# A change to a kernel

A Trainium2 kernel in Tile. Each change is traced through the code before it is run; then its result is given, and at the end why.

## The inputs

From the reference program:

~~~python
kernel_name = 'mk_gps_d2_gnn_r16_b4cb25'
~~~

The reference program's inputs, by name, type and shape:

~~~text
x: float32 [6250, 256]
src: int32 [106250]
dst: int32 [106250]
L0_gnn_W: float32 [256, 8, 32]
L0_gnn_att_src: float32 [8, 32]
L0_gnn_att_dst: float32 [8, 32]
L0_gnn_bias: float32 [256]
L0_mix_Wqkv: float32 [768, 256]
L0_mix_ln1_g: float32 [256]
L0_mix_ln1_b: float32 [256]
L0_mix_W1: float32 [256, 256]
L0_mix_b1: float32 [256]
L0_mix_W2: float32 [256, 256]
L0_mix_b2: float32 [256]
L0_mix_ln2_g: float32 [256]
L0_mix_ln2_b: float32 [256]
L0_ffn_router_w: float32 [8, 256]
L0_ffn_w1: float32 [8, 256, 256]
L0_ffn_b1: float32 [8, 256]
L0_ffn_w2: float32 [8, 256, 256]
L0_ffn_b2: float32 [8, 256]
L1_gnn_W1: float32 [4, 64, 256]
L1_gnn_a1: float32 [4, 128]
L1_gnn_W2: float32 [256, 256]
L1_gnn_a2: float32 [512]
L1_mix_W_qkv: float32 [256, 768]
L1_mix_b_qkv: float32 [768]
L1_mix_W_out: float32 [256, 256]
L1_mix_b_out: float32 [256]
L1_ffn_W1: float32 [256, 1024]
L1_ffn_b1: float32 [1024]
L1_ffn_Wg: float32 [1024, 8]
L1_ffn_bg: float32 [8]
L1_ffn_Wd: float32 [8, 1024, 256]
L1_ffn_bd: float32 [8, 256]
~~~

## The kernel

This version passes the check below. Parts that the changes do not touch are left out, as marked.

~~~python
import math
from contextlib import ExitStack
import concourse.bass as bass
import concourse.tile as tile
from concourse import mybir
from concourse._compat import with_exitstack
from concourse.masks import make_identity
F32 = mybir.dt.float32
F32R = mybir.dt.float32r
BF = mybir.dt.bfloat16
I32 = mybir.dt.int32
AF = mybir.ActivationFunctionType
ALU = mybir.AluOpType
AX = mybir.AxisListType
PSUM = bass.MemoryType.PSUM
DRAM = bass.MemoryType.DRAM
P = 128
N = 6250
D = 256
E = 106250
NB = 49
NP = NB * P
BL = N - (NB - 1) * P
NT = 18
NPC = 3
NH = NT // NPC
CAP = NT * P
# ... lines 28 to 40 stand in the diff
def ap_of(ap, offset, dims):
# ... lines 42 to 67 stand in the diff
def gps_kernel(ctx, tc, I, out, dbg=None):
    nc = tc.nc
    V, S_, G, TE, SP = nc.vector, nc.scalar, nc.gpsimd, nc.tensor, nc.sync
    dram = ctx.enter_context(tc.tile_pool(name="dram", bufs=1, space=DRAM))
    const = ctx.enter_context(tc.tile_pool(name="const", bufs=1))
    ps = ctx.enter_context(tc.tile_pool(name="ps", bufs=1, space=PSUM))
    def bank(tag):
        return ps.tile([P, 512], F32, tag=tag, bufs={"agg": 2, "at": 2, "sm": 1, "mm": 3}[tag], name=tag)
    ident = const.tile([P, P], F32, name="ident")
    make_identity(nc, ident)
    iota_row = const.tile([P, P], F32, name="iota_row")
    iota_col = const.tile([P, 1], F32, name="iota_col")
    ones = const.tile([P, P], F32, name="ones")
    V.memset(ones[:], 1.0)
# ... lines 82 to 87 stand in the diff
    rel = const.tile([P, NB, NT], BF, name="rel")
    iota_bf = const.tile([P, P], BF, name="iota_bf")
    rfm = const.tile([P, NB, NT], BF, name="rfm")
    rbm = const.tile([P, NB, NT], BF, name="rbm")
    fm = const.tile([P, NB, NT], BF, name="fm")
    lm = const.tile([P, NB, NT], BF, name="lm")
    adp0 = const.tile([P, NB, 24], BF, name="adp0")
    adp1 = const.tile([P, NB, 12], BF, name="adp1")
    adp2 = const.tile([P, NB, 3], BF, name="adp2")
    mv0 = const.tile([P, NB, 2], F32, name="mv0")
    rs0 = const.tile([P, NB], F32, name="rs0")
    nm0 = const.tile([P, NB], F32, name="nm0")
    relT = dram.tile([NB, NT, P], BF, name="relT")
    rmask = dram.tile([2, NB, P], F32, name="rmask")
    dcopy = dram.tile([P, EC], I32, name="dcopy")
    table0 = dram.tile([2 * NP, TW], F32, name="table0")
    table1 = dram.tile([2 * NP, TW], F32, name="table1")
# ... lines 105 to 126 stand in the diff
    def mm3(o, ah, al, bh, bl, start, stop):
        TE.matmul(o, ah, bh, start=start, stop=False)
        TE.matmul(o, ah, bl, start=False, stop=False)
        TE.matmul(o, al, bh, start=False, stop=stop)
    def stats(mv, x, n):
        st = sp.tile([P, CM, 6], F32, tag="bnst", bufs=2, name="bnst")
        for j in range(n):
            V.bn_stats(out=st[:, j, :], in_=x[:, j, :])
            V.bn_aggr(out=mv[:, j, :], in_=st[:, j, :])
    def rstd_of(r, nm, mv):
        S_.activation(r, mv[:, :, 1], AF.Sqrt, bias=eps5[:])
        V.reciprocal(r, r)
        V.scalar_tensor_tensor(nm, mv[:, :, 0], -1.0, r, op0=ALU.mult, op1=ALU.mult)
    def normed(o, x, r, nm, n):
        for j in range(n):
            S_.activation(o[:, j, :], x[:, j, :], AF.Identity, bias=nm[:, j:j + 1], scale=r[:, j:j + 1])
    def layernorm(o, x, n):
        mv = sp.tile([P, CM, 2], F32, tag="mv", bufs=2, name="mv")
# ... lines 145 to 148 left out
    def bcast_row(pool, name, src, width, q=None):
# ... lines 150 to 156 left out
    def kd(ap):
        return ap.rearrange("(k p) n -> p k n", p=P)
    def load_kd(pool, name, src, n, tag=None):
        t = pool.tile([P, 2, n], F32, tag=tag or name, name=name)
        SP.dma_start(t[:], kd(src))
        return t
    def split_w(pool, name, t, n):
        hi = pool.tile([P, 2, n], F32R, tag=name + "h", bufs=1, name=name + "h")
        lo = pool.tile([P, 2, n], F32R, tag=name + "l", bufs=1, name=name + "l")
# ... lines 166 to 172 left out
    def transp(pool, name, xt, n, bufs=1, w=None):
        w = w or (CW if n > 1 else P)
        hi = pool.tile([P, 2, w], F32R, tag=name + "h", bufs=bufs, name=name + "h")
        lo = pool.tile([P, 2, w], F32R, tag=name + "l", bufs=bufs, name=name + "l")
        for k in range(2):
            pt_ = bank("mm")
            for j in range(n):
                TE.transpose(pt_[:, j * P:(j + 1) * P], xt[:, j, k * P:(k + 1) * P], ident[:])
            split(hi[:, k, :n * P], lo[:, k, :n * P], pt_[:, :n * P])
        return hi, lo
    def rows_of(ap, b0, n):
        return ap[b0 * P:(b0 + n) * P, :].rearrange("(j p) f -> p j f", p=P)
    def load_nodes(t, src, b0, n):
        if b0 + n == NB and src is I["x"]:
            V.memset(t[:, n - 1, :], 0.0)
            SP.dma_start(t[:BL, n - 1, :], src[(NB - 1) * P:N, :])
            n -= 1
        if n:
# ... lines 191 to 197 stand in the diff
        l = t_("lg")
        m = t_("lm1", 1)
        V.tensor_reduce(out=m, in_=pl, axis=AX.X, op=ALU.max)
        V.tensor_tensor(out=l, in0=pl, in1=m.to_broadcast(sh), op=ALU.subtract)
        S_.activation(l, l, AF.Exp)
        s = t_("ls", 1)
        V.tensor_reduce(out=s, in_=l, axis=AX.X, op=ALU.add)
# ... lines 205 to 233 stand in the diff
        G.iota(ir[:], pattern=[[1, P]], base=0, channel_multiplier=0)
        V.tensor_copy(iota_row[:], ir[:])
        V.tensor_copy(iota_bf[:], ir[:])
# ... lines 237 to 242 stand in the diff
        SP.dma_start(dcopy[:], ap_of(dst_p, 1, [[EC, P], [1, EC]]))
        d0f = pp.tile([P, 1], F32, name="d0f")
        V.tensor_copy(d0f[:], d0[:])
        thr = pp.tile([P, P], F32, name="thr")
        V.tensor_scalar(thr[:], iota_row[:], float(P), None, op0=ALU.mult)
# ... lines 248 to 256 left out
        G.indirect_dma_start(out=drow[:], out_offset=None, in_=dcopy[:],
                             in_offset=bass.IndirectOffsetOnAxis(ap=qi[:, 0:1], axis=0))
# ... lines 259 to 263 left out
        V.tensor_reduce(out=cnt[:], in_=drf[:], axis=AX.X, op=ALU.add)
        ptr = pp.tile([P, 1], F32, name="ptr")
        V.scalar_tensor_tensor(ptr[:], q[:], float(EC), cnt[:], op0=ALU.mult, op1=ALU.add)
        pt_ = bank("sm")
# ... lines 268 to 286 left out
        end = pp.tile([P, NB], F32, name="end")
# ... lines 288 to 322 left out
    GB = 7
# ... lines 324 to 328 left out
        node = pp.tile([P, GB], F32, tag="node", bufs=2, name="node")
# ... lines 330 to 332 left out
        V.tensor_tensor(out=srcx[:, bs, :], in0=srcr[:, bs, :], in1=kp.to_broadcast([P, GB, NT]), op=ALU.mult)
        x_ = pp.tile([P, GB], F32, tag="x_", bufs=2, name="x_")
        V.scalar_tensor_tensor(x_[:], ov[:], float(NP), on[:], op0=ALU.mult, op1=ALU.add)
        V.tensor_tensor(out=srcx[:, bs, 0], in0=srcx[:, bs, 0], in1=x_[:], op=ALU.add)
        df = pp.tile([P, GB, NT + 2], F32, tag="df", bufs=1, name="df")
        V.tensor_tensor(out=df[:], in0=dsth[:, bs, :], in1=kp.to_broadcast([P, GB, NT + 2]), op=ALU.mult)
        V.tensor_tensor(out=df[:], in0=df[:], in1=ov[:, :, None].to_broadcast([P, GB, NT + 2]), op=ALU.subtract)
# ... lines 340 to 343 left out
        cur = df[:, :, 1:NT + 1]
# ... lines 345 to 399 left out
        V.tensor_reduce(out=ad, in_=pad[:, :NT * 3 * H].rearrange("p (t k h) -> p h t k", t=NT, k=3),
                        axis=AX.X, op=ALU.add)
# ... lines 402 to 404 left out
        sh = [P, H, NT]
# ... lines 406 to 410 left out
        V.scalar_tensor_tensor(e, e, slope, e, op0=ALU.mult, op1=ALU.max)
# ... lines 412 to 425 left out
        V.tensor_tensor_scan(f2, rf2, e2, NEG, op0=ALU.add, op1=ALU.max)
# ... lines 427 to 438 left out
        V.tensor_tensor(out=f, in0=f, in1=bk, op=ALU.max)
        V.tensor_tensor(out=bk, in0=fm[:, b:b + 1, :].to_broadcast(sh),
                        in1=pb[:, 0:H, None].to_broadcast(sh), op=ALU.add)
        V.tensor_tensor(out=f, in0=f, in1=bk, op=ALU.max)
        V.tensor_tensor(out=bk, in0=lm[:, b:b + 1, :].to_broadcast(sh),
                        in1=pb[:, H:2 * H, None].to_broadcast(sh), op=ALU.add)
        V.tensor_tensor(out=f, in0=f, in1=bk, op=ALU.max)
# ... lines 446 to 457 left out
        hs = slice(h * NH, (h + 1) * NH)
        s = gp.tile([P, NH, P], F32, tag="s", bufs=3, name="s")
        V.tensor_tensor(out=s[:], in0=iota_bf[:, None, :].to_broadcast([P, NH, P]),
                        in1=rel[:, b, hs, None].to_broadcast([P, NH, P]), op=ALU.is_equal)
# ... lines 462 to 471 left out
    def put_ad(adp, b, pst, c0, H):
        t = sp.tile([P, 8], F32, tag="adr", bufs=2, name="adr")[:, :H]
        V.tensor_copy(adp[:, b, 0:H], pst[:, c0:c0 + H])
        V.tensor_sub(t, pst[:, c0:c0 + H], adp[:, b, 0:H])
        V.tensor_copy(adp[:, b, H:2 * H], t)
        V.tensor_sub(t, t, adp[:, b, H:2 * H])
        V.tensor_copy(adp[:, b, 2 * H:3 * H], t)
    def overfull(table, adp, H, slope, den):
        with tc.tile_pool(name="ov", bufs=1) as op:
            def t_(tag, w, dt=F32):
                return op.tile([P, w], dt, tag=tag, name=tag)
# ... lines 483 to 556 left out
    def attention(table, adp, H, slope, done, filler, budget):
        rows = {b: gat_gather(table, b) for b in range(AHEAD)}
        pes = {0: gat_exp(0, H, slope, rows[0], gat_pre(adp, 0, H))}
        for b in range(NB):
            part = budget(b) / (NPC + 1)
            if b + AHEAD < NB:
                rows[b + AHEAD] = gat_gather(table, b + AHEAD)
            filler.run(part)
            if b + 1 < NB:
                pes[b + 1] = gat_exp(b + 1, H, slope, rows[b + 1], gat_pre(adp, b + 1, H))
            pa = bank("agg")
            pe = pes.pop(b)
            r = rows.pop(b)
            for h in range(NPC):
                gat_piece(b, h, H, r[h], pe, pa)
                filler.run(part)
            done(b, pa)
    fl = Filler()
# ... lines 575 to 582 left out
    wt = pro.tile([P, 2, 272], F32, tag="wld", bufs=1, name="wt")
# ... lines 584 to 591 left out
        wt = pro.tile([P, 2, 272], F32, tag="wld", bufs=1, name="wkv")
# ... lines 593 to 603 left out
    for ci in range(NC):
        b0, n = chunks[ci]
        normed(xs[:, b0:b0 + n], xs[:, b0:b0 + n], rs0[:, b0:b0 + n], nm0[:, b0:b0 + n], n)
        xh, xl = transp(pro, "pxt", xs[:, b0:b0 + n], n, 2)
# ... lines 608 to 614 left out
            ht = pro.tile([P, 264], F32, tag="ht", bufs=2, name="ht")
# ... lines 616 to 643 left out
    with tc.tile_pool(name="w0", bufs=1, reuse_waits="tile") as wp, \
            tc.tile_pool(name="g0", bufs=1, reuse_waits="tile") as gp:
        tw_cm = tc.tile_pool(name="tw0", bufs=2, reuse_waits="tile")
        tw = tw_cm.__enter__()
        qh, ql = split_w(wp, "q", load_kd(tw, "wq", I["L0_mix_WqT"], D, "wld")[:], D)
        m1h, m1l = split_w(wp, "m1", load_kd(tw, "wm1", I["L0_mix_W1T"], D, "wld")[:], D)
        m2 = load_kd(wp, "wm2", I["L0_mix_W2T"], D)
# ... lines 651 to 653 left out
        be1 = bcast_row(wp, "be1", I["L0_mix_ln1_b"], D)
        g2 = bcast_row(wp, "g2", I["L0_mix_ln2_g"], D)
# ... lines 656 to 672 stand in the diff
        fold(tw, wt[:, :, 260:264], wt, bcast_row(tw, "att_d", I["L1_gnn_a1d"], D), 4)
        z1h, z1l = split_w(wp, "z1", wt[:, :, :264], 264)
        tw_cm.__exit__(None, None, None)
        dp_cm = tc.tile_pool(name="d0", bufs=1, reuse_waits="tile")
        dp = dp_cm.__enter__()
        accs = {}
        def mix0(ci):
            b0, n = chunks[ci]
            nt = n * P
            x = dp.tile([P, CM, D], F32, tag="cx", bufs=3, name="cx")
            accs[ci] = x
            load_nodes(x, I["x"], b0, n)
            xn = dp.tile([P, CM, D], F32, tag="cxn", name="cxn")
# ... lines 686 to 694 left out
                ex = dp.tile([P, CW], F32, tag="he", bufs=2, name="exq")
# ... lines 696 to 728 left out
            for j in range(n):
                py = bank("mm")
                for k in range(2):
                    TE.matmul(py[:, :D], hm[:, k, j * P:(j + 1) * P], m2[:, k, :], start=(k == 0), stop=(k == 1))
                V.tensor_add(u[:, j, :], u[:, j, :], py[:, :D])
                yield .9
            layernorm(u, u, n)
            V.tensor_mul(u[:, :n], u[:, :n], bc(g2, n))
            V.tensor_add(u[:, :n], u[:, :n], bc(be2, n))
# ... lines 738 to 744 stand in the diff
            V.tensor_scalar(rd[:], pa[:, D:D + 8], 1e-16, None, op0=ALU.add)
            V.reciprocal(rd[:], rd[:])
            t = dp.tile([P, D], F32, tag="gt", bufs=2, name="gt")
            V.tensor_tensor(out=t[:].rearrange("p (h d) -> p h d", h=8),
                            in0=pa[:, :D].rearrange("p (h d) -> p h d", h=8),
                            in1=rd[:, :, None].to_broadcast([P, 8, 32]), op=ALU.mult)
# ... lines 751 to 829 stand in the diff
    with tc.tile_pool(name="w1", bufs=1, reuse_waits="tile") as wp, \
            tc.tile_pool(name="g1", bufs=1, reuse_waits="tile") as gp:
        tw_cm = tc.tile_pool(name="tw1", bufs=2, reuse_waits="tile")
        tw = tw_cm.__enter__()
        wt = tw.tile([P, 2, 272], F32, tag="wld", bufs=1, name="wt2")
        SP.dma_start(wt[:, :, :D], kd(I["L1_gnn_W2T"]))
# ... lines 836 to 853 left out
        V.tensor_reduce(out=mb[:, 0:1], in_=bk[:], axis=AX.X, op=ALU.add)
# ... lines 855 to 857 left out
        V.tensor_reduce(out=mb[:, 1:2], in_=bq_r[:], axis=AX.X, op=ALU.add)
# ... lines 859 to 877 left out
        po = bank("mm")
# ... lines 879 to 883 left out
        dp = dp_cm.__enter__()
# ... lines 885 to 890 left out
            x = dp.tile([P, CM, D], F32, tag="cx", bufs=2, name="cx1")
            SP.dma_start(x[:, :n], rows_of(xmid, b0, n))
            xn = dp.tile([P, CM, D], F32, tag="cxn", bufs=1, name="cxn1")
# ... lines 894 to 1020 left out
        for ci in range(NC):
            fl.add(mix1(ci))
        attention(table1, adp1, 4, 0.01, gat1_done, fl, lambda b: 9.0)
        fl.drain()
# ... lines 1025 to 1027 left out
    with tc.tile_pool(name="w2", bufs=1, reuse_waits="tile") as wp, \
            tc.tile_pool(name="g2", bufs=1, reuse_waits="tile") as gp:
        dp_cm = tc.tile_pool(name="d2", bufs=1, reuse_waits="tile")
        dp = dp_cm.__enter__()
        f1h = wp.tile([P, 2, 1024], F32R, name="f1h")
        f1l = wp.tile([P, 2, 1024], F32R, name="f1l")
        for q_ in range(4):
            t = dp.tile([P, 2, D], F32, tag="hf", name="fwl")
            SP.dma_start(t[:], kd(I["L1_ffn_W1"])[:, :, q_ * D:(q_ + 1) * D])
            split(f1h[:, :, q_ * D:(q_ + 1) * D], f1l[:, :, q_ * D:(q_ + 1) * D], t[:])
        fb1 = col_vec(wp, "fb1", I["L1_ffn_b1"], 8)
# ... lines 1039 to 1070 stand in the diff
            acc = accs[ci]
            rd = sp.tile([P, 8], F32, tag="rd", bufs=2, name="rd2")
            V.tensor_scalar(rd[:, :1], pa[:, 257:258], 1e-30, None, op0=ALU.max)
# ... lines 1074 to 1081 stand in the diff
            for m in range(8):
                ph_ = bank("mm")
                ms = slice(m * P, (m + 1) * P)
                for k in range(2):
                    mm3(ph_[:, :nt], f1h[:, k, ms], f1l[:, k, ms], xh[:, k, :nt], xl[:, k, :nt], k == 0, k == 1)
                S_.activation(h[:, m, :nt], ph_[:, :nt], AF.Gelu, bias=fb1[:, m:m + 1])
                yield .33 * nt / P
        def gate(ci):
# ... lines 1090 to 1217 stand in the diff
                    yield 3.6 if i < n - 1 else -3.6
# ... lines 1219 to 1232 stand in the diff
        dp_cm.__exit__(None, None, None)
def layout(a):
# ... lines 1235 to 1241 left out
    src, dst = a["src"], a["dst"]
# ... lines 1243 to 1271 left out
~~~

## The check

Each version is built for the chip and then run in the instruction-level simulator with its race detector on. The run must end, and the outputs must be finite and agree with the reference within bounds. A version can fail by a data race, a semaphore race, a deadlock, NaN or inf, wrong values, a read of memory that it has not written, or a refusal by the build. The simulator fills memory that was never written with NaN and refuses most reads of bytes that still belong to an earlier tile. Tile gives a tile its slot at its first write; tiles of one tag take their slots in the order in which the code first writes them, while other ready work may be reordered; a deadlock over slots is found when the kernel is built.

## Change 1, to the kernel above

~~~diff
--- before.py
+++ after.py
@@ -28,13 +28,12 @@
 TW = 264
 MT = 7 * P
 EC = 831
-CH = [3] * 15 + [2] * 2
+CM = 2
+CW = CM * P
+SC0 = [16, 14, 10, 6, 3]
 SC = [20, 16, 13]
-SCM = max(SC)
-CM = max(CH)
-CW = CM * P
-FM = 2
-FW = FM * P
+SCM = max(SC0 + SC)
+TM = max(2 * max(SC0), max(SC)) + 7
 NEG = -1e30
 PAD_DST = 1 << 20
 AHEAD = 2
@@ -42,26 +41,27 @@
     return bass.AP(tensor=ap.tensor, offset=ap.offset + offset, ap=[list(d) for d in dims])
 class Filler:
     def __init__(self):
-        self.q = []
-        self.first = []
-        self.free = True
-    def add(self, gen):
-        self.q.append(gen)
-    def add_first(self, gen):
-        self.first.append(gen)
+        self.first, self.rest, self.cur = [], [], None
+    def add(self, gen, first=False):
+        (self.first if first else self.rest).append(gen)
     def run(self, budget):
-        while budget > 0 and (self.q or self.first):
-            if self.first and self.free:
-                for cost in self.first.pop(0):
-                    budget -= abs(cost)
+        while budget > 0:
+            if self.cur is None:
+                for q in (self.first, self.rest):
+                    if q:
+                        self.cur = q.pop(0)
+                        break
+                else:
+                    return
+            try:
+                cost = next(self.cur)
+            except StopIteration:
+                self.cur = None
                 continue
-            try:
-                cost = next(self.q[0])
-                self.free = cost < 0
-                budget -= abs(cost)
-            except StopIteration:
-                self.q.pop(0)
-                self.free = True
+            budget -= abs(cost)
+            if cost < 0:
+                self.rest.insert(0, self.cur)
+                self.cur = None
     def drain(self):
         self.run(1e30)
 @with_exitstack
@@ -82,6 +82,14 @@
     eps5 = const.tile([P, 1], F32, name="eps5")
     V.memset(eps5[:], 1e-5)
     tie = const.tile([P, 8], F32, name="tie")
+    tri = const.tile([P, P], BF, name="tri")
+    onesb = const.tile([P, P], BF, name="onesb")
+    V.memset(onesb[:], 1.0)
+    ntile = const.tile([P, TM], F32, name="ntile")
+    nsh = const.tile([P, 8, SCM], F32, name="nsh")
+    V.memset(nsh[:], 1.0)
+    V.memset(nsh[:, :, 0:1], 0.0)
+    pw = const.tile([P, NB, 2], F32, name="pw")
     srcx = const.tile([P, NB, NT], I32, name="srcx")
     nov = const.tile([P, 1], I32, name="nov")
     keep = const.tile([P, NB], F32, name="keep")
@@ -105,22 +113,21 @@
     meta = dram.tile([MT, 4], I32, name="meta")
     xmid = dram.tile([NP, D], F32, name="xmid")
     xmix = dram.tile([NP, D], F32, name="xmix")
+    xn0 = [dram.tile([n * P, D], F32, name=f"xn0_{i}") for i, n in enumerate(SC0)]
+    yb0 = [dram.tile([(2 * n + 7) * P, D], F32, name=f"yb0_{i}") for i, n in enumerate(SC0)]
+    xr0 = dram.tile([NP, D], F32, name="xr0")
     xn3 = [dram.tile([n * P, D], F32, name=f"xn3_{i}") for i, n in enumerate(SC)]
     xres = dram.tile([NP, D], F32, name="xres")
     ybuf = [dram.tile([(n + 7) * P, D], F32, name=f"ybuf_{i}") for i, n in enumerate(SC)]
     sp = ctx.enter_context(tc.tile_pool(name="sp", bufs=2))
-    chunks = []
-    for n in CH:
-        chunks.append((sum(CH[:len(chunks)]), n))
-    NC = len(CH)
-    sc0 = [sum(SC[:i]) for i in range(len(SC))]
-    chunks2 = []
-    for b0, n in zip(sc0, SC):
-        while n:
-            m = min(FM, n)
-            chunks2.append((b0, m))
-            b0 += m
-            n -= m
+    def cut(sizes):
+        starts = [sum(sizes[:i]) for i in range(len(sizes))]
+        return starts, [(b0 + i, min(CM, n - i)) for b0, n in zip(starts, sizes) for i in range(0, n, CM)]
+    sc00, chunks = cut(SC0)
+    sc0, chunks2 = cut(SC)
+    NC = len(chunks)
+    def at(starts, b):
+        return max(i for i in range(len(starts)) if starts[i] <= b)
     def split(hi, lo, src):
         S_.activation(hi, src, AF.Copy)
         V.tensor_sub(lo, src, hi.bitcast(F32))
@@ -191,7 +198,7 @@
             SP.dma_start(t[:, :n], rows_of(src, b0, n))
     def bc(v, n):
         return v[:, None, :].to_broadcast([P, n, D])
-    def top(c, pl, n, ntop):
+    def top(pl, n, masks, ws):
         sh = [P, n, 8]
         def t_(tag, w=8):
             return sp.tile([P, CM, w], F32, tag=tag, bufs=2, name=tag)[:, :n, :]
@@ -205,29 +212,105 @@
         V.reciprocal(s, s)
         V.tensor_tensor(out=l, in0=l, in1=s.to_broadcast(sh), op=ALU.mult)
         tb = tie[:, None, :].to_broadcast(sh)
-        tot = None
-        for i in range(ntop):
-            V.tensor_reduce(out=m, in_=l, axis=AX.X, op=ALU.max)
+        for i, (mk, w) in enumerate(zip(masks, ws)):
+            V.tensor_reduce(out=w, in_=l, axis=AX.X, op=ALU.max)
             k = t_("lk")
-            V.tensor_tensor(out=k, in0=l, in1=m.to_broadcast(sh), op=ALU.is_equal)
+            V.tensor_tensor(out=k, in0=l, in1=w.to_broadcast(sh), op=ALU.is_equal)
             V.tensor_tensor(out=k, in0=k, in1=tb, op=ALU.mult)
             f = t_("lf", 1)
             V.tensor_reduce(out=f, in_=k, axis=AX.X, op=ALU.max)
-            V.tensor_tensor(out=k, in0=k, in1=f.to_broadcast(sh), op=ALU.is_equal)
-            if i == 0:
-                V.tensor_tensor(out=c, in0=k, in1=m.to_broadcast(sh), op=ALU.mult)
-                if ntop > 1:
-                    tot = t_("ltot", 1)
-                    V.tensor_copy(tot, m)
-                    V.scalar_tensor_tensor(l, k, -2.0, l, op0=ALU.mult, op1=ALU.add)
-            else:
-                V.tensor_add(tot, tot, m)
-                V.tensor_tensor(out=k, in0=k, in1=m.to_broadcast(sh), op=ALU.mult)
-                V.tensor_add(c, c, k)
-        if ntop > 1:
-            V.tensor_scalar(tot, tot, 1e-12, None, op0=ALU.max)
-            V.reciprocal(tot, tot)
-            V.tensor_tensor(out=c, in0=c, in1=tot.to_broadcast(sh), op=ALU.mult)
+            V.tensor_tensor(out=mk, in0=k, in1=f.to_broadcast(sh), op=ALU.is_equal)
+            if i + 1 < len(masks):
+                V.scalar_tensor_tensor(l, mk, -2.0, l, op0=ALU.mult, op1=ALU.add)
+    def route(dp, masks, nb, stride):
+        K = len(masks)
+        T = K * nb + 7
+        def t_(tag, shape, dt=F32, bufs=1):
+            return dp.tile(shape, dt, tag="r" + tag, bufs=bufs, name="r" + tag)
+        mk = masks[0][:, :nb, :]
+        if K > 1:
+            mk = t_("mk", [P, SCM, 8], BF)[:, :nb, :]
+            V.tensor_add(mk, masks[0][:, :nb, :], masks[1][:, :nb, :])
+        mf = mk.rearrange("p b e -> p (b e)")
+        pw_ = bank("sm")
+        pt_ = pw_[:, 256:]
+        TE.matmul(pw_[:, :nb * 8], tri[:], mf, start=True, stop=True)
+        TE.matmul(pt_[:, :nb * 8], onesb[:], mf, start=True, stop=True)
+        tot = t_("tot", [P, 8, SCM])
+        V.tensor_copy(tot[:, :, :nb], pt_[:, :nb * 8].rearrange("p (b e) -> p e b", e=8))
+        if nb < SCM:
+            V.memset(tot[:, :, nb:], 0.0)
+        inc = t_("inc", [P, 8, SCM])
+        V.tensor_tensor_scan(inc[:].rearrange("p e b -> p (e b)"), nsh[:].rearrange("p e b -> p (e b)"),
+                             tot[:].rearrange("p e b -> p (e b)"), 0.0, op0=ALU.mult, op1=ALU.add)
+        cti = t_("cti", [P, 8], I32)
+        V.tensor_scalar(cti[:], inc[:, :, SCM - 1], 127.0, None, op0=ALU.add)
+        V.tensor_scalar(cti[:], cti[:], 7, None, op0=ALU.arith_shift_right)
+        ct = t_("ct", [P, 8])
+        V.tensor_copy(ct[:], cti[:])
+        end = t_("end", [P, 8])
+        V.tensor_tensor_scan(end[:], ones[:, :8], ct[:], 0.0, op0=ALU.mult, op1=ALU.add)
+        st = t_("st", [P, 8])
+        V.tensor_sub(st[:], end[:], ct[:])
+        V.tensor_scalar(st[:], st[:], float(P), None, op0=ALU.mult)
+        V.tensor_sub(inc[:], inc[:], tot[:])
+        V.tensor_tensor(out=inc[:], in0=inc[:], in1=st[:, :, None].to_broadcast([P, 8, SCM]), op=ALU.add)
+        V.tensor_tensor(out=inc[:, :, :nb], in0=inc[:, :, :nb],
+                        in1=pw_[:, :nb * 8].rearrange("p (b e) -> p e b", e=8), op=ALU.add)
+        slot = t_("slot", [P, K, SCM])
+        for i in range(K):
+            V.tensor_tensor(out=tot[:, :, :nb], in0=inc[:, :, :nb],
+                            in1=masks[i][:, :nb, :].rearrange("p b e -> p e b"), op=ALU.mult)
+            V.tensor_reduce(out=slot[:, i, :nb], in_=tot[:, :, :nb].rearrange("p e b -> p b e"), axis=AX.X, op=ALU.add)
+        sli = t_("sli", [P, K, SCM], I32, 2)
+        V.tensor_copy(sli[:, :, :nb], slot[:, :, :nb])
+        ki = t_("ki", [P, K, SCM], I32)
+        V.tensor_scalar(ki[:, :, :nb], sli[:, :, :nb], 7, None, op0=ALU.arith_shift_right)
+        kf = t_("kf", [P, K, SCM])
+        V.tensor_copy(kf[:, :, :nb], ki[:, :, :nb])
+        V.scalar_tensor_tensor(slot[:, :, :nb], kf[:, :, :nb], -float(P), slot[:, :, :nb], op0=ALU.mult, op1=ALU.add)
+        te = t_("te", [P, TM, 7], BF)
+        V.tensor_tensor(out=te[:, :T], in0=ntile[:, :T, None].to_broadcast([P, T, 7]),
+                        in1=end[:, None, :7].to_broadcast([P, T, 7]), op=ALU.is_ge)
+        tf = t_("tf", [P, TM])
+        V.tensor_reduce(out=tf[:, :T], in_=te[:, :T], axis=AX.X, op=ALU.add)
+        ti = t_("ti", [P, TM], I32, 2)
+        V.tensor_scalar(ti[:, :T], tf[:, :T], float(stride), None, op0=ALU.mult)
+        sel = t_("sel", [8, TM], F32R, 2)
+        V.tensor_scalar(sel[:, :T], tf[:8, :T], iota_col[:8, 0:1], None, op0=ALU.is_equal)
+        yield 3.0
+        pp_ = bank("sm")
+        for j in range(nb):
+            for i in range(K):
+                oh = t_("oh", [P, P], BF, 2)
+                V.tensor_scalar(oh[:], iota_bf[:], slot[:, i, j:j + 1], None, op0=ALU.is_equal)
+                kt = t_("kt", [P, 2, TM], BF, 2)
+                V.tensor_scalar(kt[:, 0, :T], ntile[:, :T], kf[:, i, j:j + 1], iota_col[:, 0:1],
+                                op0=ALU.is_equal, op1=ALU.mult)
+                V.tensor_scalar(kt[:, 1, :T], ntile[:, :T], kf[:, i, j:j + 1], float(j),
+                                op0=ALU.is_equal, op1=ALU.mult)
+                TE.matmul(pp_[:, :2 * TM], oh[:], kt[:].rearrange("p a t -> p (a t)"),
+                          start=(j == 0 and i == 0), stop=(j == nb - 1 and i == K - 1))
+            yield .3
+        nf = t_("nf", [P, TM])
+        V.tensor_copy(nf[:, :T], pp_[:, :T])
+        node = t_("node", [P, TM], I32, 2)
+        V.scalar_tensor_tensor(node[:, :T], pp_[:, TM:TM + T], float(P), nf[:, :T], op0=ALU.mult, op1=ALU.add)
+        yield 1.0
+        return T, sli, node, ti, sel
+    def split8(pool, tw, name, src):
+        t = tw.tile([8, D], F32, tag="b8", name="b8")
+        SP.dma_start(t[:], src)
+        hi = pool.tile([8, D], F32R, name=name + "h")
+        lo = pool.tile([8, D], F32R, name=name + "l")
+        split(hi[:], lo[:], t[:])
+        return hi, lo
+    def add_bias(o, sel, g, b):
+        s_ = sel[:, g:g + 1].to_broadcast([8, P])
+        TE.matmul(o, s_, b[0][:], start=False, stop=False)
+        TE.matmul(o, s_, b[1][:], start=False, stop=True)
+    def gathered(o, src, ix):
+        G.indirect_dma_start(out=o, out_offset=None, in_=src, in_offset=bass.IndirectOffsetOnAxis(ap=ix, axis=0))
     src_p, dst_p = I["src"], I["dst"]
     def edge_ranges(pp):
         ir = pp.tile([P, P], I32, name="ir")
@@ -237,6 +320,8 @@
         ic = pp.tile([P, 1], I32, name="ic")
         G.iota(ic[:], pattern=[[0, 1]], base=0, channel_multiplier=1)
         V.tensor_copy(iota_col[:], ic[:])
+        V.tensor_copy(ntile[:], iota_row[:, :TM])
+        V.tensor_scalar(tri[:], iota_row[:], iota_col[:, 0:1], None, op0=ALU.is_gt)
         V.tensor_scalar(tie[:], iota_row[:, :8], -1.0, 8.0, op0=ALU.mult, op1=ALU.add)
         d0 = pp.tile([P, 1], I32, name="d0")
         SP.dma_start(d0[:], ap_of(dst_p, 1, [[EC, P], [1, 1]]))
@@ -656,17 +741,15 @@
         be2 = bcast_row(wp, "be2", I["L0_mix_ln2_b"], D)
         gb = bcast_row(wp, "gb", I["L0_gnn_bias"], D)
         rt = load_kd(wp, "rt", I["L0_ffn_rT"], 8)
-        w1h = wp.tile([P, 8, 2, D], F32R, name="w1h")
-        w1l = wp.tile([P, 8, 2, D], F32R, name="w1l")
+        w1e = wp.tile([P, 8, 2, D], F32, name="w1e")
         w2e = wp.tile([P, 8, 2, D], F32, name="w2e")
         for e in range(8):
-            t = load_kd(tw, "wexp", I["L0_ffn_w1"][e], D, "wld")
-            split(w1h[:, e], w1l[:, e], t[:])
+            SP.dma_start(w1e[:, e], kd(I["L0_ffn_w1"][e]))
             SP.dma_start(w2e[:, e], kd(I["L0_ffn_w2"][e]))
-        b1e = wp.tile([P, 8, 2], F32, name="b1e")
-        SP.dma_start(b1e[:], I["L0_ffn_b1"].rearrange("e (k p) -> p e k", p=P))
-        b2e = wp.tile([8, D], F32, name="b2e")
-        SP.dma_start(b2e[:], I["L0_ffn_b2"])
+        w1f = w1e[:].rearrange("p e k n -> p (e k n)")
+        w2f = w2e[:].rearrange("p e k n -> p (e k n)")
+        b1e = split8(wp, tw, "b1e", I["L0_ffn_b1"])
+        b2e = split8(wp, tw, "b2e", I["L0_ffn_b2"])
         wt = tw.tile([P, 2, 272], F32, tag="wld1", bufs=1, name="wt1")
         SP.dma_start(wt[:, :, :D], kd(I["L1_gnn_W1T"]))
         fold(tw, wt[:, :, 256:260], wt, bcast_row(tw, "att_s", I["L1_gnn_a1s"], D), 4)
@@ -738,7 +821,7 @@
             V.tensor_add(x[:, :n], x[:, :n], u[:, :n])
             yield 0.1
         def gat0_done(b, pa):
-            ci = next(i for i in range(NC) if chunks[i][0] <= b < chunks[i][0] + chunks[i][1])
+            ci = at([c[0] for c in chunks], b)
             acc = accs[ci]
             j = b - chunks[ci][0]
             rd = sp.tile([P, 8], F32, tag="rd", bufs=2, name="rd")
@@ -751,79 +834,121 @@
             V.tensor_add(t[:], t[:], gb[:])
             V.scalar_tensor_tensor(acc[:, j, :], t[:], 0.0, acc[:, j, :], op0=ALU.max, op1=ALU.add)
             if j == chunks[ci][1] - 1:
-                fl.add(moe(ci))
+                fl.add(gate0(ci), True)
                 if ci + 2 < NC:
-                    fl.add(mix0(ci + 2))
-        def moe(ci):
+                    fl.add(mix0(ci + 2), True)
+                s = at(sc00, b)
+                if b == sc00[s] + SC0[s] - 1:
+                    fl.add(experts0(s))
+        masks = {}
+        def gate0(ci):
             acc = accs.pop(ci)
             b0, n = chunks[ci]
             nt = n * P
+            s = at(sc00, b0)
+            c0 = b0 - sc00[s]
             xn = dp.tile([P, CM, D], F32, tag="cxn", name="cxn2")
             layernorm(xn, acc, n)
+            SP.dma_start(rows_of(xn0[s], c0, n), xn[:, :n])
             V.tensor_add(acc[:, :n], acc[:, :n], xn[:, :n])
-            xh, xl = transp(dp, "xt", xn, n)
+            SP.dma_start(rows_of(xr0, b0, n), acc[:, :n])
+            xT = dp.tile([P, 2, CW], F32, tag="u", name="xTg")
+            for k in range(2):
+                pt_ = bank("mm")
+                for j in range(n):
+                    TE.transpose(pt_[:, j * P:(j + 1) * P], xn[:, j, k * P:(k + 1) * P], ident[:])
+                S_.activation(xT[:, k, :nt], pt_[:, :nt], AF.Copy)
             yield .25 * n
             pl = bank("sm")
             for j in range(n):
-                i = 0
                 for k in range(2):
-                    for xx in (xh, xl):
-                        TE.matmul(pl[:, j * 8:(j + 1) * 8], xx[:, k, j * P:(j + 1) * P].bitcast(F32), rt[:, k, :],
-                                  start=(i == 0), stop=(i == 3))
-                        i += 1
-            cmb = sp.tile([P, CM, 8], F32, tag="cmb", bufs=2, name="cmb")
-            top(cmb[:, :n], pl[:, :n * 8].rearrange("p (j e) -> p j e", e=8), n, 2)
-            yield .9 * n
-            pcT = bank("sm")
-            for j in range(n):
-                TE.transpose(pcT[:8, j * P:(j + 1) * P], cmb[:, j, :], ident[:])
-            cT = sp.tile([8, CW], F32, tag="cT", bufs=1, name="cT")
-            S_.activation(cT[:, :nt], pcT[:8, :nt], AF.Copy)
-            for j in range(n):
-                pb_ = bank("mm")
-                TE.matmul(pb_[:, :D], cT[:, j * P:(j + 1) * P], b2e[:], start=True, stop=True)
-                V.tensor_add(acc[:, j, :], acc[:, j, :], pb_[:, :D])
-                yield .5
-            for e in range(8):
-                h = dp.tile([P, 2, CW], F32, tag="he", bufs=2, name="he")
-                for m in range(2):
-                    ph_ = bank("mm")
+                    TE.matmul(pl[:, j * 8:(j + 1) * 8], xT[:, k, j * P:(j + 1) * P], rt[:, k, :],
+                              start=(k == 0), stop=(k == 1))
+            if c0 == 0:
+                masks[s] = [dp.tile([P, SCM, 8], BF, tag=f"mk{i}", bufs=2, name=f"mk{i}") for i in range(2)]
+            ws = [pw[:, b0:b0 + n, i:i + 1] for i in range(2)]
+            top(pl[:, :n * 8].rearrange("p (j e) -> p j e", e=8), n, [m[:, c0:c0 + n, :] for m in masks[s]], ws)
+            tot = sp.tile([P, CM, 1], F32, tag="ltot", bufs=2, name="ltot")
+            V.tensor_add(tot[:, :n], ws[0], ws[1])
+            V.tensor_scalar(tot[:, :n], tot[:, :n], 1e-12, None, op0=ALU.max)
+            V.reciprocal(tot[:, :n], tot[:, :n])
+            V.tensor_tensor(out=pw[:, b0:b0 + n, :], in0=pw[:, b0:b0 + n, :], in1=tot[:, :n].to_broadcast([P, n, 2]),
+                            op=ALU.mult)
+            yield 1.0 * n
+        def experts0(s):
+            nb, bb = SC0[s], sc00[s]
+            T, sli, node, ti, sel = yield from route(dp, masks.pop(s), nb, 2 * D)
+            xg, hs = {}, {}
+            def fetch(g):
+                xg[g] = dp.tile([P, D], F32, tag="xg", bufs=3, name="xg")
+                gathered(xg[g][:], xn0[s][:], node[:, g:g + 1])
+            def turned(t, tag):
+                pt_ = bank("mm")
+                for k in range(2):
+                    TE.transpose(pt_[:, k * P:(k + 1) * P], t[:, k * P:(k + 1) * P], ident[:])
+                o = dp.tile([P, 2, P], F32, tag=tag, bufs=2, name=tag)
+                S_.activation(o[:].rearrange("p k n -> p (k n)"), pt_[:, :D], AF.Copy)
+                return o
+            def layer(t, w, r, b, g):
+                po = bank("mm")
+                for k in range(2):
+                    TE.matmul(po[:, :D], t[:, k, :], w[:, bass.ds(r + k * D, D)], start=(k == 0), stop=False)
+                add_bias(po[:, :D], sel, g, b)
+                return po
+            for g in range(2):
+                fetch(g)
+            yield 3.0
+            for g in range(T + 1):
+                if g + 2 < T:
+                    fetch(g + 2)
+                if g < T:
+                    xT = turned(xg.pop(g), "xT")
+                    r = TE.value_load(ti[0:1, g:g + 1], min_val=0, max_val=7 * 2 * D)
+                    ph = layer(xT, w1f, r, b1e, g)
+                    h = dp.tile([P, D], F32, tag="eh", bufs=2, name="eh")
+                    S_.activation(h[:], ph[:, :D], AF.Gelu)
+                    hs[g] = h, r
+                if g:
+                    h, r = hs.pop(g - 1)
+                    py = layer(turned(h, "hT"), w2f, r, b2e, g - 1)
+                    y = dp.tile([P, D], F32, tag="ey", bufs=2, name="ey")
+                    S_.activation(y[:], py[:, :D], AF.Copy)
+                    SP.dma_start(yb0[s][(g - 1) * P:g * P, :], y[:])
+                yield -2.6
+            for b0, n in chunks:
+                if not bb <= b0 < bb + nb:
+                    continue
+                acc = dp.tile([P, CM, D], F32, tag="cr", bufs=2, name="cr")
+                SP.dma_start(acc[:, :n], rows_of(xr0, b0, n))
+                for j in range(n):
+                    for i in range(2):
+                        yg = dp.tile([P, D], F32, tag="yg", bufs=3, name="yg")
+                        gathered(yg[:], yb0[s][:], sli[:, i, b0 + j - bb:b0 + j - bb + 1])
+                        V.scalar_tensor_tensor(acc[:, j, :], yg[:], pw[:, b0 + j, i:i + 1], acc[:, j, :],
+                                               op0=ALU.mult, op1=ALU.add)
+                SP.dma_start(rows_of(xmid, b0, n), acc[:, :n])
+                mv = mv0[:, b0:b0 + n, :]
+                stats(mv, acc, n)
+                rstd_of(rs0[:, b0:b0 + n], nm0[:, b0:b0 + n], mv)
+                xn = dp.tile([P, CM, D], F32, tag="cxn", name="cxn3")
+                normed(xn, acc, rs0[:, b0:b0 + n], nm0[:, b0:b0 + n], n)
+                yield .5 * n
+                xh, xl = transp(dp, "xt", xn, n)
+                yield .25 * n
+                for j in range(n):
+                    ph = bank("mm")
                     for k in range(2):
-                        ms = slice(m * P, (m + 1) * P)
-                        mm3(ph_[:, :nt], w1h[:, e, k, ms], w1l[:, e, k, ms], xh[:, k, :nt], xl[:, k, :nt],
-                            k == 0, k == 1)
-                    S_.activation(h[:, m, :nt], ph_[:, :nt], AF.Gelu, bias=b1e[:, e, m:m + 1])
-                    yield .33 * n
-                for j in range(n):
-                    py = bank("mm")
-                    for k in range(2):
-                        TE.matmul(py[:, :D], h[:, k, j * P:(j + 1) * P], w2e[:, e, k, :],
-                                  start=(k == 0), stop=(k == 1))
-                    V.scalar_tensor_tensor(acc[:, j, :], py[:, :D], cmb[:, j, e:e + 1], acc[:, j, :],
-                                           op0=ALU.mult, op1=ALU.add)
-                    yield .9
-            SP.dma_start(rows_of(xmid, b0, n), acc[:, :n])
-            mv = mv0[:, b0:b0 + n, :]
-            stats(mv, acc, n)
-            rstd_of(rs0[:, b0:b0 + n], nm0[:, b0:b0 + n], mv)
-            xn = dp.tile([P, CM, D], F32, tag="cxn", name="cxn3")
-            normed(xn, acc, rs0[:, b0:b0 + n], nm0[:, b0:b0 + n], n)
-            xh, xl = transp(dp, "xt", xn, n)
-            yield .25 * n
-            for j in range(n):
-                ph = bank("mm")
-                for k in range(2):
-                    js = slice(j * P, (j + 1) * P)
-                    mm3(ph[:, :264], xh[:, k, js], xl[:, k, js], z1h[:, k, :], z1l[:, k, :], k == 0, k == 1)
-                ht = dp.tile([P, TW], F32, tag="ht", bufs=2, name="ht1")
-                S_.activation(ht[:], ph[:, :TW], AF.Copy)
-                put_ad(adp1, b0 + j, ph, 260, 4)
-                SP.dma_start(table1[(b0 + j) * P:(b0 + j + 1) * P, :], ht[:])
-                yield .7
+                        js = slice(j * P, (j + 1) * P)
+                        mm3(ph[:, :264], xh[:, k, js], xl[:, k, js], z1h[:, k, :], z1l[:, k, :], k == 0, k == 1)
+                    ht = dp.tile([P, TW], F32, tag="ht", bufs=2, name="ht1")
+                    S_.activation(ht[:], ph[:, :TW], AF.Copy)
+                    put_ad(adp1, b0 + j, ph, 260, 4)
+                    SP.dma_start(table1[(b0 + j) * P:(b0 + j + 1) * P, :], ht[:])
+                    yield .7 if j < n - 1 else -.7
         fl.add(mix0(0))
         fl.add(mix0(1))
         fl.drain()
-        attention(table0, adp0, 8, 0.2, gat0_done, fl, lambda b: 20.0)
+        attention(table0, adp0, 8, 0.2, gat0_done, fl, lambda b: 14.0)
         fl.drain()
         dp_cm.__exit__(None, None, None)
     overfull(table1, adp1, 4, 0.01, den1)
@@ -1039,32 +1164,19 @@
         wg = wp.tile([P, 8, 8], F32, name="wg")
         SP.dma_start(wg[:], kd(I["L1_ffn_Wg"]))
         bg = bcast_row(wp, "bg", I["L1_ffn_bg"], 8)
-        bd = wp.tile([8, D], F32, name="bd")
-        SP.dma_start(bd[:], I["L1_ffn_bd"])
+        bd = split8(wp, dp, "bd", I["L1_ffn_bd"])
         wd = wp.tile([P, 8, 8, D], F32, name="wd")
         for e in range(8):
             SP.dma_start(wd[:, e], kd(I["L1_ffn_Wd"][e]))
         wdf = wd[:].rearrange("p e k n -> p (e k n)")
-        tri = wp.tile([P, P], BF, name="tri")
-        V.tensor_scalar(tri[:], iota_row[:], iota_col[:, 0:1], None, op0=ALU.is_gt)
-        onesb = wp.tile([P, P], BF, name="onesb")
-        V.memset(onesb[:], 1.0)
-        ntile = wp.tile([P, 32], F32, name="ntile")
-        V.tensor_copy(ntile[:], iota_row[:, :32])
-        nsh = wp.tile([P, 8, SCM], F32, name="nsh")
-        V.memset(nsh[:], 1.0)
-        V.memset(nsh[:, :, 0:1], 0.0)
-        pw = wp.tile([P, NB], F32, name="pw")
         accs = {}
         masks = {}
         def acc2(ci):
             b0, n = chunks2[ci]
-            accs[ci] = dp.tile([P, FM, D], F32, tag="cx", bufs=3, name="cx2")
+            accs[ci] = dp.tile([P, CM, D], F32, tag="cx", bufs=3, name="cx2")
             SP.dma_start(accs[ci][:, :n], rows_of(xmix, b0, n))
-        def sc_of(b):
-            return next(i for i in range(len(SC)) if sc0[i] <= b < sc0[i] + SC[i])
         def gat2_done(b, pa):
-            ci = next(i for i in range(len(chunks2)) if chunks2[i][0] <= b < chunks2[i][0] + chunks2[i][1])
+            ci = at([c[0] for c in chunks2], b)
             j = b - chunks2[ci][0]
             if j == 0 and ci + 1 < len(chunks2):
                 acc2(ci + 1)
@@ -1074,8 +1186,8 @@
             V.reciprocal(rd[:, :1], rd[:, :1])
             V.scalar_tensor_tensor(acc[:, j, :], pa[:, :D], rd[:, 0:1], acc[:, j, :], op0=ALU.mult, op1=ALU.add)
             if j == chunks2[ci][1] - 1:
-                fl.add_first(gate(ci))
-                s = sc_of(b)
+                fl.add(gate(ci), True)
+                s = at(sc0, b)
                 if b == sc0[s] + SC[s] - 1:
                     fl.add(experts(s))
         def hidden(h, xh, xl, nt):
@@ -1090,128 +1202,53 @@
             acc = accs.pop(ci)
             b0, n = chunks2[ci]
             nt = n * P
-            xn = dp.tile([P, FM, D], F32, tag="cxn", bufs=1, name="cxnf")
+            xn = dp.tile([P, CM, D], F32, tag="cxn", bufs=1, name="cxnf")
             layernorm(xn, acc, n)
-            s = sc_of(b0)
-            SP.dma_start(rows_of(xn3[s], b0 - sc0[s], n), xn[:, :n])
-            xh, xl = transp(dp, "xt", xn, n, 1, FW)
+            s = at(sc0, b0)
+            c0 = b0 - sc0[s]
+            SP.dma_start(rows_of(xn3[s], c0, n), xn[:, :n])
+            SP.dma_start(rows_of(xres, b0, n), acc[:, :n])
+            xh, xl = transp(dp, "xt", xn, n)
             yield .25 * n
-            h = dp.tile([P, 8, FW], F32, tag="hf", name="hf")
+            h = dp.tile([P, 8, CW], F32, tag="hf", name="hf")
             yield from hidden(h, xh, xl, nt)
             pl = bank("sm")
             for j in range(n):
                 for k in range(8):
                     TE.matmul(pl[:, j * 8:(j + 1) * 8], h[:, k, j * P:(j + 1) * P], wg[:, k, :],
                               start=(k == 0), stop=(k == 7))
-            lg = sp.tile([P, FM, 8], F32, tag="lgt", bufs=2, name="lgt")
+            lg = sp.tile([P, CM, 8], F32, tag="lgt", bufs=2, name="lgt")
             V.tensor_tensor(out=lg[:, :n], in0=pl[:, :n * 8].rearrange("p (j e) -> p j e", e=8),
                             in1=bg[:, None, :].to_broadcast([P, n, 8]), op=ALU.add)
-            cmb = sp.tile([P, FM, 8], F32, tag="cmb", bufs=2, name="cmbf")
-            top(cmb[:, :n], lg[:, :n], n, 1)
-            V.tensor_reduce(out=pw[:, b0:b0 + n], in_=cmb[:, :n], axis=AX.X, op=ALU.add)
-            s = sc_of(b0)
-            if b0 == sc0[s]:
+            if c0 == 0:
                 masks[s] = dp.tile([P, SCM, 8], BF, tag="mk", bufs=2, name="mk")
-            V.tensor_scalar(masks[s][:, b0 - sc0[s]:b0 - sc0[s] + n, :], cmb[:, :n], 0.0, None, op0=ALU.is_gt)
-            pcT = bank("sm")
-            for j in range(n):
-                TE.transpose(pcT[:8, j * P:(j + 1) * P], cmb[:, j, :], ident[:])
-            cT = sp.tile([8, FW], F32, tag="cT", bufs=1, name="cTf")
-            S_.activation(cT[:, :nt], pcT[:8, :nt], AF.Copy)
+            top(lg[:, :n], n, [masks[s][:, c0:c0 + n, :]], [pw[:, b0:b0 + n, 0:1]])
             yield 2.0 * n
-            for j in range(n):
-                pb_ = bank("mm")
-                TE.matmul(pb_[:, :D], cT[:, j * P:(j + 1) * P], bd[:], start=True, stop=True)
-                V.tensor_add(acc[:, j, :], acc[:, j, :], pb_[:, :D])
-            SP.dma_start(rows_of(xres, b0, n), acc[:, :n])
-            yield .5 * n
         def experts(s):
             nb, bb = SC[s], sc0[s]
-            T = nb + 7
-            mk = masks.pop(s)
-            mf = mk[:, :nb, :].rearrange("p b e -> p (b e)")
-            pw_ = bank("sm")
-            pt_ = pw_[:, 256:]
-            TE.matmul(pw_[:, :nb * 8], tri[:], mf, start=True, stop=True)
-            TE.matmul(pt_[:, :nb * 8], onesb[:], mf, start=True, stop=True)
-            def t_(tag, shape, dt=F32, bufs=1):
-                return dp.tile(shape, dt, tag=tag, bufs=bufs, name=tag)
-            tot = t_("rt_tot", [P, 8, SCM])
-            V.tensor_copy(tot[:, :, :nb], pt_[:, :nb * 8].rearrange("p (b e) -> p e b", e=8))
-            if nb < SCM:
-                V.memset(tot[:, :, nb:], 0.0)
-            inc = t_("rt_inc", [P, 8, SCM])
-            V.tensor_tensor_scan(inc[:].rearrange("p e b -> p (e b)"), nsh[:].rearrange("p e b -> p (e b)"),
-                                 tot[:].rearrange("p e b -> p (e b)"), 0.0, op0=ALU.mult, op1=ALU.add)
-            cti = t_("rt_cti", [P, 8], I32)
-            V.tensor_scalar(cti[:], inc[:, :, SCM - 1], 127.0, None, op0=ALU.add)
-            V.tensor_scalar(cti[:], cti[:], 7, None, op0=ALU.arith_shift_right)
-            ct = t_("rt_ct", [P, 8])
-            V.tensor_copy(ct[:], cti[:])
-            end = t_("rt_end", [P, 8])
-            V.tensor_tensor_scan(end[:], ones[:, :8], ct[:], 0.0, op0=ALU.mult, op1=ALU.add)
-            st = t_("rt_st", [P, 8])
-            V.tensor_sub(st[:], end[:], ct[:])
-            V.tensor_scalar(st[:], st[:], float(P), None, op0=ALU.mult)
-            V.tensor_sub(inc[:], inc[:], tot[:])
-            V.tensor_tensor(out=inc[:], in0=inc[:], in1=st[:, :, None].to_broadcast([P, 8, SCM]), op=ALU.add)
-            V.tensor_tensor(out=inc[:, :, :nb], in0=inc[:, :, :nb],
-                            in1=pw_[:, :nb * 8].rearrange("p (b e) -> p e b", e=8), op=ALU.add)
-            V.tensor_tensor(out=inc[:, :, :nb], in0=inc[:, :, :nb],
-                            in1=mk[:, :nb, :].rearrange("p b e -> p e b"), op=ALU.mult)
-            slot = t_("rt_slot", [P, SCM])
-            V.tensor_reduce(out=slot[:, :nb], in_=inc[:, :, :nb].rearrange("p e b -> p b e"), axis=AX.X, op=ALU.add)
-            sli = t_("rt_sli", [P, SCM], I32, 2)
-            V.tensor_copy(sli[:, :nb], slot[:, :nb])
-            ki = t_("rt_ki", [P, SCM], I32)
-            V.tensor_scalar(ki[:, :nb], sli[:, :nb], 7, None, op0=ALU.arith_shift_right)
-            kf = t_("rt_kf", [P, SCM])
-            V.tensor_copy(kf[:, :nb], ki[:, :nb])
-            pf = t_("rt_pf", [P, SCM])
-            V.scalar_tensor_tensor(pf[:, :nb], kf[:, :nb], -float(P), slot[:, :nb], op0=ALU.mult, op1=ALU.add)
-            te = t_("rt_te", [P, 32, 7])
-            V.tensor_tensor(out=te[:, :T], in0=ntile[:, :T, None].to_broadcast([P, T, 7]),
-                            in1=end[:, None, :7].to_broadcast([P, T, 7]), op=ALU.is_ge)
-            tf = t_("rt_tf", [P, 32])
-            V.tensor_reduce(out=tf[:, :T], in_=te[:, :T], axis=AX.X, op=ALU.add)
-            ti = t_("rt_ti", [P, 32], I32, 2)
-            V.tensor_scalar(ti[:, :T], tf[:, :T], float(8 * D), None, op0=ALU.mult)
-            yield 3.0
-            pp_ = bank("sm")
-            for j in range(nb):
-                oh = t_("rt_oh", [P, P], F32, 2)
-                V.tensor_scalar(oh[:], iota_row[:], pf[:, j:j + 1], None, op0=ALU.is_equal)
-                nid = t_("rt_nid", [P, 1], F32, 2)
-                V.tensor_scalar(nid[:], iota_col[:], float(j * P), None, op0=ALU.add)
-                kt = t_("rt_kt", [P, 32], F32, 2)
-                V.tensor_scalar(kt[:, :T], ntile[:, :T], kf[:, j:j + 1], nid[:, 0:1], op0=ALU.is_equal, op1=ALU.mult)
-                TE.matmul(pp_[:, :T], oh[:], kt[:, :T], start=(j == 0), stop=(j == nb - 1))
-                yield .3
-            node = t_("rt_node", [P, 32], I32, 2)
-            V.tensor_copy(node[:, :T], pp_[:, :T])
+            T, sli, node, ti, sel = yield from route(dp, [masks.pop(s)], nb, 8 * D)
             xgs = {}
             def fetch(g):
-                n = min(FM, T - g)
-                xgs[g] = dp.tile([P, FM, D], F32, tag="xg", bufs=2, name="xg")
-                for i in range(n):
-                    G.indirect_dma_start(out=xgs[g][:, i, :], out_offset=None, in_=xn3[s][:],
-                                         in_offset=bass.IndirectOffsetOnAxis(ap=node[:, g + i:g + i + 1], axis=0))
+                xgs[g] = dp.tile([P, CM, D], F32, tag="xg", bufs=2, name="xg")
+                for i in range(min(CM, T - g)):
+                    gathered(xgs[g][:, i, :], xn3[s][:], node[:, g + i:g + i + 1])
             fetch(0)
             yield 3.
-            for g in range(0, T, FM):
-                if g + FM < T:
-                    fetch(g + FM)
-                n = min(FM, T - g)
-                xh, xl = transp(dp, "xt", xgs.pop(g), n, 1, FW)
+            for g in range(0, T, CM):
+                if g + CM < T:
+                    fetch(g + CM)
+                n = min(CM, T - g)
+                xh, xl = transp(dp, "xt", xgs.pop(g), n)
                 yield .25 * n
-                h = dp.tile([P, 8, FW], F32, tag="hf", name="hx")
+                h = dp.tile([P, 8, CW], F32, tag="hf", name="hx")
                 yield from hidden(h, xh, xl, n * P)
                 for i in range(n):
                     r = TE.value_load(ti[0:1, g + i:g + i + 1], min_val=0, max_val=7 * 8 * D)
                     py = bank("mm")
                     for k in range(8):
                         TE.matmul(py[:, :D], h[:, k, i * P:(i + 1) * P], wdf[:, bass.ds(r + k * D, D)],
-                                  start=(k == 0), stop=(k == 7))
+                                  start=(k == 0), stop=False)
+                    add_bias(py[:, :D], sel, g + i, bd)
                     yt = dp.tile([P, D], F32, tag="yt", bufs=2, name="yt")
                     S_.activation(yt[:], py[:, :D], AF.Copy)
                     SP.dma_start(ybuf[s][(g + i) * P:(g + i + 1) * P, :], yt[:])
@@ -1219,14 +1256,13 @@
             for j in range(nb):
                 b = bb + j
                 yg = dp.tile([P, D], F32, tag="yg", bufs=2, name="yg")
-                G.indirect_dma_start(out=yg[:], out_offset=None, in_=ybuf[s][:],
-                                     in_offset=bass.IndirectOffsetOnAxis(ap=sli[:, j:j + 1], axis=0))
+                gathered(yg[:], ybuf[s][:], sli[:, 0, j:j + 1])
                 xr = dp.tile([P, D], F32, tag="xr", bufs=2, name="xr")
                 SP.dma_start(xr[:], xres[b * P:(b + 1) * P, :])
-                V.scalar_tensor_tensor(xr[:], yg[:], pw[:, b:b + 1], xr[:], op0=ALU.mult, op1=ALU.add)
+                V.scalar_tensor_tensor(xr[:], yg[:], pw[:, b, 0:1], xr[:], op0=ALU.mult, op1=ALU.add)
                 r = BL if b == NB - 1 else P
                 SP.dma_start(out["out"][b * P:b * P + r, :], xr[:r])
-                yield .5
+                yield -.5
         acc2(0)
         attention(table0, adp2, 1, 0.01, gat2_done, fl, lambda b: 18.0)
         fl.drain()
~~~

### Trace

1. The diff, hunk by hunk.
- Constants: `CM = 2`, `CW = 256`, `SC0 = [16, 14, 10, 6, 3]` (sum 49), `SCM = 20`, `TM = max(32, 20) + 7 = 39`.
- Filler: two queues plus `cur`; a negative cost puts the current generator back at the head of `rest`.
- Const tiles: `tri`, `onesb`, `ntile`, `nsh`, `pw` become kernel-wide. DRAM: `xn0`, `yb0`, `xr0`.
- `top` writes masks and weights. `route` is shared by both layers, using tags `rmk` to `rnode` and two "sm" banks.
- `split8`, `add_bias`, `gathered` are new helpers.
- Layer 0: `w1e` in F32, split biases, `gate0`, `experts0`; budget 14.
- Layer 1: `experts` uses `route`, and the bias moves into the expert matmul.

2. Filler. `yield -2.6` in `experts0` does `self.rest.insert(0, self.cur)`, so the next pick takes from `first`, then returns to that same generator. Positive yields keep `cur`. `pp_ = bank("sm")` in `route` lives over `yield .3`, which is positive, so no `gate0` can claim the single "sm" bank meanwhile. Whether the attention code uses "sm" is in left-out lines. The `cxn3` tile of `experts0` ends within positive yields, since the only later negative one is after the last `j`.

3. Constants and first writers. `ntile` is copied from `iota_row[:, :TM]`, after `V.tensor_copy(iota_row[:], ir[:])`; `tri` comes after `iota_col`. `nsh` gets two memsets. Each is written before `route`. `pw` is filled by `top` through `ws` before `V.tensor_add(tot[:, :n], ws[0], ws[1])`. These names have their writers.

4. `top`. For two masks, trip 0 writes `w`, forms `k`, writes `mk`, and lowers `l` by 2 where `mk` is 1; trip 1 takes the second maximum. The mask holds 0 and 1, exact in BF. Both `masks` tiles are filled over chunks of 2 blocks; with 3 blocks in the last group, `cut` gives chunks of 2 and 1, covering it.

5. `route`, first half, s = 0: nb = 16, K = 2, T = 39. `pw_[:, :128]` and `pt_[:, :128]` sit in columns 0..127 and 256..383 of one bank; the largest nb*8 is 160, so they do not overlap. Two `start=True` matmuls in one bank clear bits only; each group is one matmul, so nothing accumulates later. The Trainium skill's PSUM page says `first_mm` clears has_written bits, not data, which closes that. `tot` beyond nb is memset. `slot`, `sli`, `kf` are read at `:nb` only. The DVE instructions take one PSUM tensor each.

6. Is the number of tiles enough? 2*nb blocks of entries over 8 experts need at most 2*nb + 7 tiles, which is T. `yb0` has (2n+7)*128 rows. Padded slots give node 0, a valid row of `xn0`. `sli` points below T*128, and the loop to `T + 1` stores g - 1 = 0..T-1, so the gather reads written rows.

7. `route`, second half. The tile is `kt = t_("kt", [P, 2, TM], BF, 2)`, 78 columns. Its writers are `V.tensor_scalar(kt[:, 0, :T], ...)` and `V.tensor_scalar(kt[:, 1, :T], ...)`. The reader is `TE.matmul(pp_[:, :2 * TM], oh[:], kt[:].rearrange("p a t -> p (a t)"), ...)`, which takes all 78 columns. Are columns T..38 of each half ever written?
- s = 0: T = 39 = TM. Both halves are full and the matmul reads 78 written columns.
- s = 1: nb = 14, T = 35. Each trip makes a new tile in one of the two `rkt` slots; columns 35..38 and 74..77 are not written by it, and the matmul reads them. Those bytes were last written by a `kt` tile of s = 0, an earlier tile.
- s = 2: T = 27; s = 4: T = 13, with 26 unwritten columns per half.
- Layer 1: T = 27, 23 and 20, all below 39, in a new `dp` pool, so there the first tile has unwritten columns too.
No memset of `kt` is printed, and `t_` only calls `dp.tile`. The previous code read `kt[:, :T]`, the written part; the flattened read drops that bound.

8. Does the garbage reach a result? `nf` copies `pp_[:, :T]` and `node` reads `pp_[:, TM:TM + T]`, and a matmul column depends on its own moving column, so values would survive. The read itself is still of bytes the tile never wrote, which the simulator refuses.

9. Other reads of that kind in `route`: `te[:, :T]`, `tf[:, :T]` and `ntile[:, :T]` all stop at T. `inc[:, :, SCM - 1]` is written in full by the scan. Only `kt` is read past its written part.

10. Operands. `oh` and `kt` are both BF, with entries at most 127, exact. `sel` is F32R, written by the vector engine as `split` writes `lo`; `add_bias` pairs F32R with F32R and has 8 partitions on each side. Its broadcast makes a 128-column stationary operand, and it continues the group with `start=False`. The dynamic slice reaches 7*512 + 256 + 256 = 4096, the width of `w1f`; layer 1 reaches 7*2048 + 2048 = 16384, the width of `wdf`. GPSIMD touches only SBUF and DRAM.

11. Space and slots. `w1e` in F32 takes 16 KiB per partition where two F32R tiles took 32 KiB, so layer 0 gains room, and CM falls from 3 to 2. Mask tiles have two slots per tag: `gate0` of s = 2 first writes its mask 14 blocks after s = 0 completes, with a budget of 14 per block, while the whole of `experts0(0)` costs about 140 units. The mix0 costs are partly left out, so this stays a minor risk.

12. Weighing. The `kt` read in step 7 happens on every schedule, at s = 1 of layer 0 and again in layer 1. It is legal in shape, so the build should take it; the run should be stopped at the first `route` matmul with T below 39. The expected failure is a read of bytes that the current tile has not written; the slot question in step 11 comes behind it.

Verdict before the run: it reads memory that it has not written, or goes out of bounds (chance of passing: 5 in 100).

### Result

The version read memory that it had not written, or went out of bounds.

~~~text
RuntimeError: Attempt to read data for sbuf tensor rkt_13606 (id: 1948) accessed memory that's potentially conflicting with
  - rkt_8170 (line 229, id: 1183)
~~~

## Why change 1 failed

Another version passed the same check. Against the failing version:

~~~diff
--- before.py
+++ after.py
@@ -284,18 +284,18 @@
             for i in range(K):
                 oh = t_("oh", [P, P], BF, 2)
                 V.tensor_scalar(oh[:], iota_bf[:], slot[:, i, j:j + 1], None, op0=ALU.is_equal)
-                kt = t_("kt", [P, 2, TM], BF, 2)
-                V.tensor_scalar(kt[:, 0, :T], ntile[:, :T], kf[:, i, j:j + 1], iota_col[:, 0:1],
+                kt = t_("kt", [P, 2 * TM], BF, 2)
+                V.tensor_scalar(kt[:, :T], ntile[:, :T], kf[:, i, j:j + 1], iota_col[:, 0:1],
                                 op0=ALU.is_equal, op1=ALU.mult)
-                V.tensor_scalar(kt[:, 1, :T], ntile[:, :T], kf[:, i, j:j + 1], float(j),
+                V.tensor_scalar(kt[:, T:2 * T], ntile[:, :T], kf[:, i, j:j + 1], float(j),
                                 op0=ALU.is_equal, op1=ALU.mult)
-                TE.matmul(pp_[:, :2 * TM], oh[:], kt[:].rearrange("p a t -> p (a t)"),
+                TE.matmul(pp_[:, :2 * T], oh[:], kt[:, :2 * T],
                           start=(j == 0 and i == 0), stop=(j == nb - 1 and i == K - 1))
             yield .3
         nf = t_("nf", [P, TM])
         V.tensor_copy(nf[:, :T], pp_[:, :T])
         node = t_("node", [P, TM], I32, 2)
-        V.scalar_tensor_tensor(node[:, :T], pp_[:, TM:TM + T], float(P), nf[:, :T], op0=ALU.mult, op1=ALU.add)
+        V.scalar_tensor_tensor(node[:, :T], pp_[:, T:2 * T], float(P), nf[:, :T], op0=ALU.mult, op1=ALU.add)
         yield 1.0
         return T, sli, node, ti, sel
     def split8(pool, tw, name, src):
~~~

The tile is `kt = t_("kt", [P, 2, TM], BF, 2)`: 2 × 39 = 78 columns. Its two writers stop at T (`kt[:, 0, :T]` and `kt[:, 1, :T]`), while the matmul reads `kt[:].rearrange("p a t -> p (a t)")`, all 78.

For the first group T = 2·16 + 7 = 39, so every column is written. For the second, T = 2·14 + 7 = 35: columns 35..38 and 74..77 are read but not written by that tile, and in its slot they still belong to an earlier `rkt` tile. That is what the message says: `rkt_13606` reads bytes conflicting with `rkt_8170`. That the reader is of the second group is likely; the message names the tiles, not the group.

The deciding rule, that most reads of bytes still belonging to an earlier tile are refused, comes from the stated check and the message. The repair packs the halves at `kt[:, :T]` and `kt[:, T:2 * T]` and reads `kt[:, :2 * T]`, with `pp_[:, T:2 * T]` to match, so every byte read is written: a cure.

On a chip (not run) the stray columns reach only PSUM columns that `pp_[:, :T]` and `pp_[:, TM:TM + T]` leave unread, since the Trainium skill's matmul is `lhsT.T @ rhs`, column by column. Only the checker objects.

The trace in hindsight. Step 7 decided it: writers bounded by T, a reader over all 78 columns, T dropping from 39 to 35. Its cause is the reported one, and step 8 rightly found the values harmless.

Step 11 is false in "14 blocks after s = 0 completes": group 0 ends at block 15, the third group starts at block 30, and its first chunk (30, 2) queues `gate0` at block 31, so 16 blocks. The 140 units recount to about 139. The doubt on mask slots raised there belongs to lines the passing version keeps; its pass settles that for the simulator. Step 2 left attention's use of "sm" to unprinted lines, and step 11 noted that the `mix0` costs are partly unprinted.

To carry over. When a tile sized for the largest case is reused with a smaller extent, check that a flattened or whole-tile read keeps the same bound as the writes, for every group size and not just the largest.
